# A change to a kernel

A Trainium2 kernel in raw Bass. Each change is traced through the code before it is run; then its result is given, and at the end why.

## The inputs

The reference program's inputs, by name, type and shape:

~~~text
L0_attn_a_hidden_states: float32 [2, 2048, 256]
L0_attn_a_Wq: float32 [256, 256]
L0_attn_a_Wk: float32 [256, 256]
L0_attn_a_Wv: float32 [256, 256]
L0_attn_a_Wc: float32 [256, 256]
L0_attn_a_terrace_mix: float32 [64]
L0_attn_a_index_decays: float32 [16, 64]
L0_attn_a_mega_decays: float32 [16]
L0_attn_b_w_gate: float32 [256, 4]
L0_attn_b_w_q: float32 [256, 128]
L0_attn_b_w_k: float32 [4, 256, 128]
L0_attn_b_w_v: float32 [4, 256, 256]
L0_attn_b_w_gk1: float32 [4, 256, 16]
L0_attn_b_w_gk2: float32 [4, 16, 128]
L0_attn_b_b_gk: float32 [4, 128]
L0_attn_b_w_ks: float32 [256, 128]
L0_attn_b_w_vs: float32 [256, 256]
L0_attn_b_w_gk1s: float32 [256, 16]
L0_attn_b_w_gk2s: float32 [16, 128]
L0_attn_b_b_gks: float32 [128]
L0_attn_b_w_g: float32 [256, 256]
L0_attn_b_w_o: float32 [256, 256]
L0_attn_b_norm_w: float32 [64]
L0_ffn_gate_w: float32 [16, 256]
L0_ffn_w_gate: float32 [16, 256, 128]
L0_ffn_w_up: float32 [16, 256, 128]
L0_ffn_w_down: float32 [16, 128, 256]
L0_ffn_ws_gate: float32 [256, 128]
L0_ffn_ws_up: float32 [256, 128]
L0_ffn_ws_down: float32 [128, 256]
~~~

## The kernel

This version passes the check below. Parts that the changes do not touch are left out, as marked.

~~~python
import numpy as np
import concourse.bass as bass
from concourse import mybir
from contextlib import ExitStack
F32 = mybir.dt.float32
BF16 = mybir.dt.bfloat16
U32 = mybir.dt.uint32
ALU = mybir.AluOpType
ACT = mybir.ActivationFunctionType
AX = mybir.AxisListType
ds = bass.ds
P = 128
B, L, D = 2, 2048, 256
T = B * L
KC = D // P
NT = L // P
LN_EPS = 1e-5
H, DH, SEG = 16, 16, 64
R = L // SEG
# ... lines 20 to 22 left out
CW = 512
EV = DH + 1
# ... lines 25 to 27 left out
SLOTS = 6
class Mem:
    def __init__(self, nc, ctx, tag):
        self.nc, self.ctx, self.tag = nc, ctx, tag
        self.sems = []
        ctx.callback(self.clear)
    def sb(self, name, shape, dt=F32):
        return self.ctx.enter_context(self.nc.sbuf_tensor(self.tag + name, shape, dt))
    def ps(self, name, shape, dt=F32):
        return self.ctx.enter_context(self.nc.psum_tensor(self.tag + name, shape, dt))
    def sem(self, name):
        self.sems.append(self.nc.alloc_semaphore(self.tag + name))
        return self.sems[-1]
    def clear(self):
        self.nc.clear_and_free_semaphores(self.sems)
# ... lines 43 to 48 left out
def make_identity(pool, ident, made):
    pool.memset(ident[:, :], 0.0).then_inc(made, 1)
    pool.wait_ge(made, 1)
    pool.affine_select(out=ident[:, :], in_=ident[:, :], compare_op=ALU.not_equal, fill=1.0, base=0,
# ... lines 53 to 59 stand in the diff
        W = G * P
        NS = T // W
# ... lines 62 to 81 stand in the diff
        p_k = [m.ps(f"k{j}", [P, 2, D]) for j in range(2)]
        tmix, dec = m.sb("tmix", [P, 1]), m.sb("dec", [P, H])
        lam, lam_raw = m.sb("lam", [R, H]), m.sb("lam_raw", [R, H])
        gap, gap_i = m.sb("gap", [R, R]), m.sb("gap_i", [R, R], mybir.dt.int32)
        cin, cmade, s_lam, cdone, cut, spread = (m.sem(k) for k in ("const_in", "const_made", "lam", "const_done", "cut", "spread"))
        w_in, made, ones_set = m.sem("w_in"), m.sem("made"), m.sem("ones_set")
        x_in = [m.sem(f"x_in{n}") for n in range(NS)]
        s_stat, s_var, s_varied, s_rstd, s_nb, s_hn = (m.sem(k) for k in ("stat", "var", "varied", "rstd", "nbias", "hn"))
        s_gate, s_T1 = m.sem("gate_exp"), m.sem("gate_sum")
        s_T, s_hT, s_qk, s_full = (m.sem(k) for k in ("T", "hT", "qk", "full"))
# ... lines 92 to 99 stand in the diff
        def _(sp):
            for n in range(NS):
                if n:
                    sp.dma_start(x_s[:, n, :, :], x[n * W:(n + 1) * W, :].rearrange("(t p) d -> p t d", p=P)
                                 ).then_inc(x_in[n], 16)
                else:
# ... lines 106 to 110 left out
                    sp.dma_start(lam_raw[:, :], mega_decays.to_broadcast([R, H])).then_inc(cin, 16)
# ... lines 112 to 114 left out
            for n in range(NS):
                b, st, u = n // NSB, n % NSB, n % 2
                if n == NSB + 1:
                    for v in range(2):
                        sp.wait_ge(stored[0][v], NSB // 2 * 6 * 16)
                    sp.wait_ge(tok_out[0], NSB * 16)
                    slot = 0
                    for lo, hi in Q_PARTS:
                        for p in range(lo, hi):
                            sp.dma_start(sq[slot * DH:(slot + 1) * DH, 0, :], q_parts[p, 0:DH, :]).then_inc(head_in, 16)
                            slot += 1
                if n == NSB + 2:
                    slot = 0
                    for p, reps in enumerate(K_REPS):
                        for _ in range(reps):
                            sp.dma_start(sk[slot * DH:(slot + 1) * DH, 0, :], k_parts[p, 0:DH, :]).then_inc(head_in, 16)
                            slot += 1
                    sp.dma_start(kh[:, 0, :], k_tok[0, :, :]).then_inc(head_in, 16)
                    sp.dma_start(vh[:, 0, :], v_tok[0, :, :]).then_inc(head_in, 16)
                    sp.dma_start(vs[0:SEG, 0, EV:NT * EV], v_tok[0, SEG:P, 0:(NT - 1) * EV]).then_inc(head_in, 16)
                    sp.dma_start(vs[SEG:P, 0, :], v_tok[0, 0:SEG, :]).then_inc(head_in, 16)
                for i, j in enumerate(ORDER):
# ... lines 137 to 149 stand in the diff
                        sp.dma_start(decay[j * R:(j + 1) * R, :, :], decay[0:R, :, :]).then_inc(spread, 16)
                if st % 2:
                    t0, t1 = (st - 1) * G, (st + 1) * G
# ... lines 153 to 167 stand in the diff
            pool.memset(ident[:, :], 0.0).then_inc(made, 1)
            pool.wait_ge(made, 2)
            pool.affine_select(out=ident[:, :], in_=ident[:, :], compare_op=ALU.not_equal, fill=1.0, base=0,
                               pattern=[[-1, P]], channel_multiplier=1).then_inc(made, 1)
            pool.memset(eid[:, :, :], 0.0).then_inc(cmade, 1)
# ... lines 173 to 187 left out
            pool.tensor_copy(identb[:, :], ident[:, :]).then_inc(made, 1)
            for z in range(2):
                ins = pool.tensor_copy(mask[:, z, :].rearrange("p (s c) -> p s c", s=2),
                                       mask32[:, :].unsqueeze(1).to_broadcast([P, 2, TW]))
            ins.then_inc(made, 1)
# ... lines 193 to 210 stand in the diff
                                       pattern=[[0, H], [1, R]], channel_multiplier=-1).then_inc(cut, 1)
            pool.wait_ge(g_p2, 2 * NS)
        @block.vector
        def _(dve):
# ... lines 215 to 240 left out
            nc.vector.reciprocal(tw[:, :], tw_1[:, :])
            for n in range(NS):
                u = n % 2
                if n >= 2:
# ... lines 245 to 270 stand in the diff
        def _(act):
            def normalise(n):
                act.wait_ge(s_nb, n + 1)
                if n:
                    act.wait_ge(s_T, n * KC)
                for t in range(G):
                    ins = nc.scalar.activation(hn[:, t, :], x_s[:, n, t, :], ACT.Identity, bias=nbias[:, n, t:t + 1],
                                               scale=rstd[:, n, t:t + 1])
                ins.then_inc(s_hn, 1)
            def keep_turned(n):
                for k in range(KC):
# ... lines 282 to 284 left out
                    nc.scalar.copy(hT[:, n % 2, k, :], p_T[k][:, :]).then_inc(s_hT, 1)
            def keep_full(n, i):
                j = ORDER[i]
                act.wait_ge(s_qk, 4 * n + i + 1)
# ... lines 289 to 307 stand in the diff
            nc.scalar.activation(tw_e[:, :], tmix[:, :], ACT.Exp, scale=-1.0).then_inc(s_gate, 1)
            for u in range(2):
                nc.scalar.activation(eid[u * SEG:(u + 1) * SEG, :, u], dec[u * SEG:(u + 1) * SEG, :],
# ... lines 311 to 314 left out
            for h in range(H):
                nc.scalar.activation(decay[0:R, h, :], gap[:, :], ACT.Exp, scale=lam[:, h:h + 1]).then_inc(cdone, 1)
# ... lines 317 to 330 left out
        def _(pe):
# ... lines 332 to 340 left out
            def dims(n, i):
# ... lines 342 to 344 left out
                for k in range(KC):
                    ins = nc.tensor.matmul(p_qk[v % 3][:, :], wqk_s[:, j // 2, k, j % 2 * P:(j % 2 + 1) * P],
                                           hT[:, n % 2, k, :], start=(k == 0), stop=(k == KC - 1))
                ins.then_inc(s_qk, 1)
            def values(n, i):
                if n or i:
                    pe.wait_ge(s_vv, 2 * n + i)
                for t in range(2):
                    at = (2 * i + t) * P
                    for k in range(KC):
                        ins = nc.tensor.matmul(p_v[:, t, :], hT[:, n % 2, k, at:at + P], wv_s[:, k, :], start=(k == 0),
                                               stop=(k == KC - 1))
                ins.then_inc(s_v, 1)
            def turn_keys(n, i):
                pe.wait_ge(s_full, 4 * n + 2)
                if n:
                    pe.wait_ge(s_kk, 2 * (n - 1) + i + 1)
                for t in range(2):
# ... lines 363 to 369 stand in the diff
            for n in range(NS):
                pe.wait_ge(s_hT, (n + 1) * KC)
                for i in range(4):
# ... lines 373 to 379 left out
CH = 1024
NQ = 4
KK = 3
# ... lines 383 to 391 stand in the diff
        NG = NHEAD * NQ
        PAD = R - 2
        NB = CH // P
# ... lines 395 to 398 left out
        def blocks(q):
            every = [(s, j, c0, w) for s, t in enumerate(QUADS[q]) for j, (c0, w) in enumerate(chunks(t))]
            small = [[b for b in every if b[3] == w] for w in sorted({b[3] for b in every if b[3] <= CW})]
# ... lines 402 to 408 stand in the diff
            return g // NQ * UH + first[g % NQ] + k
        def unit_end(g):
            return unit(g, 0) + 1 + len(units[g % NQ])
        e_at = [P * t * (t - 1) // 2 for t in range(NT)]
        kvo = m.sb("kvo", [P, NT, KVW])
        E = m.sb("E", [P, P * NT * (NT - 1) // 2 + 4 * P])
        Tt = m.sb("Tt", [P, NQ, NQ, TW])
        TTs = m.sb("TTs", [P, 2, NQ * P])
        mn, rs = m.sb("mn", [P, NQ, NQ, KK]), m.sb("rs", [P, NQ, NQ, KK])
        top, diff = m.sb("top", [P, 2, NQ]), m.sb("diff", [P, 2, NQ, KK])
        f, fr = m.sb("f", [P, NQ, NQ, KK]), m.sb("fr", [P, NQ, KK])
        half = m.sb("half", [P, NQ, P // 2])
# ... lines 421 to 427 left out
        S = [m.ps(f"S{j}", [P, CH]) for j in range(NS_B)]
        pcs = m.ps("pcs", [P, CW])
        M = m.ps("M", [P, CW])
        s_ready = m.sem("ready")
# ... lines 432 to 439 left out
        s_TT, s_TTs, s_O, s_invt, s_Y = m.sem("TT"), m.sem("TTs"), m.sem("OT"), m.sem("inv_t"), m.sem("Y")
        s_P, s_pc, s_pT, s_pTs = m.sem("pcs_mm"), m.sem("pcs_copy"), m.sem("pcsT_mm"), m.sem("pcsT_copy")
        s_kvo, s_KV, s_kvr, s_K2 = m.sem("kvo"), m.sem("KV"), m.sem("kvr"), m.sem("K2")
        s_own, kvc_in, s_keep = m.sem("own"), m.sem("kvc_in"), m.sem("keep")
# ... lines 444 to 447 left out
        def _(sp):
            def load_qk(n):
                u, slot = n % 2, 0
                for lo, hi in Q_PARTS:
                    for part in range(lo, hi):
                        sp.dma_start(sq[slot * DH:(slot + 1) * DH, u, :],
                                     q_parts[part, n * DH:(n + 1) * DH, :]).then_inc(qk_in[u], 16)
                        slot += 1
                slot = 0
                for part, reps in enumerate(K_REPS):
                    for _ in range(reps):
                        sp.dma_start(sk[slot * DH:(slot + 1) * DH, u, :],
                                     k_parts[part, n * DH:(n + 1) * DH, :]).then_inc(qk_in[u], 16)
                        slot += 1
            def load_kv(n):
                u = n % 2
                sp.dma_start(kh[:, u, :], k_tok[n, :, :]).then_inc(kv_in[u], 16)
                sp.dma_start(vh[:, u, :], v_tok[n, :, :]).then_inc(kv_in[u], 16)
                sp.dma_start(vs[0:SEG, u, EV:NT * EV], v_tok[n, SEG:P, 0:(NT - 1) * EV]).then_inc(kv_in[u], 16)
                sp.dma_start(vs[SEG:P, u, :], v_tok[n, 0:SEG, :]).then_inc(kv_in[u], 16)
            load_qk(1)
            load_kv(1)
# ... lines 470 to 475 stand in the diff
                    load_kv(n + 2)
                sp.wait_ge(s_kvn, n + 1)
                sp.dma_start(kv_dram[n, :, :, :].rearrange("d r e -> r d e"),
                             kvn[:, n % 2, :].rearrange("r (d e) -> r d e", d=DH)).then_inc(kv_out[n % 2], 16)
                if n == H + 1:
                    for u in range(2):
                        sp.wait_ge(kv_out[u], 16 * (n // 2 + 1))
                    sp.dma_start(kvc[:, :, :, :], kv_dram[0:H, :, :, :].rearrange("(j h) d r e -> (h d) j r e", j=KC)
                                 ).then_inc(kvc_in, 16)
                    sp.dma_start(q0[:, :, :], q_full[:, 0:4 * P].rearrange("(k p) t -> p k t", k=KC)).then_inc(ahead, 16)
                    sp.dma_start(x0[:, :, :], rows(x, 0, 4)).then_inc(ahead, 16)
                    sp.dma_start(wc_s[:, :, :], wc).then_inc(ahead, 16)
            sp.wait_ge(ahead, 48)
            for u in range(2):
                sp.wait_ge(kv_out[u], 16 * (NHEAD // 2))
# ... lines 491 to 498 stand in the diff
            def differences(g):
                pool.wait_ge(s_top, g + 1)
                pool.tensor_tensor(diff[:, g % 2, :, :], mn[:, g % NQ, :, :],
                                   top[:, g % 2, :].unsqueeze(2).to_broadcast([P, NQ, KK]), ALU.subtract
                                   ).then_inc(s_diff, 1)
            def totals(g):
# ... lines 505 to 507 left out
                pool.tensor_tensor(fr[:, :, :], f[:, q, :, :], rs[:, q, :, :], ALU.mult).then_inc(s_w, 1)
# ... lines 509 to 512 left out
            def shares(g):
# ... lines 514 to 521 left out
                pool.tensor_tensor(c2[:, g % 2, :, :, PAD:PAD + 2],
                                   fi[:, :, :].unsqueeze(3).to_broadcast([P, NQ, KK, 2]),
                                   eid[:, h, :].unsqueeze(1).unsqueeze(1).to_broadcast([P, NQ, KK, 2]),
                                   ALU.mult).then_inc(s_c2, 1)
            def diag_sums(g):
# ... lines 527 to 534 left out
                    pool.tensor_tensor(half[:, :, 0:w], half[:, :, 0:w], half[:, :, w:2 * w], ALU.add).then_inc(s_half, 1)
                    step += 1
                pool.wait_ge(s_half, step)
                pool.tensor_tensor(rs[:, g % NQ, :, 0], half[:, :, 0], half[:, :, 1], ALU.add).then_inc(s_ds, 1)
# ... lines 539 to 544 stand in the diff
                        pool.wait_ge(s_KV, n)
                k3 = kh[:, u, :].rearrange("p (t d) -> p t d", t=NT)
                v3 = vh[:, u, :].rearrange("p (t e) -> p t e", t=NT)
                for t in range(t0, t1):
                    ins = pool.tensor_tensor(kvo[:, t, 0:DH * DH].rearrange("p (d e) -> p d e", d=DH),
                                             k3[:, t, :].unsqueeze(2).to_broadcast([P, DH, DH]),
                                             v3[:, t, 0:DH].unsqueeze(1).to_broadcast([P, DH, DH]), ALU.mult)
                if t1 == NT:
# ... lines 553 to 570 left out
            pool.memset(own[:, :, :], 1.0).then_inc(s_own, 1)
# ... lines 572 to 588 left out
        def _(act):
            act.wait_ge(s_ready, 1)
# ... lines 591 to 614 left out
            def keep_pcs(n):
# ... lines 616 to 618 left out
                nc.scalar.copy(pcs_s[:, :], pcs[:, :]).then_inc(s_pc, 1)
            def keep_pcsT(n):
# ... lines 621 to 623 left out
                nc.scalar.copy(pcsT[:, :], M[:, :]).then_inc(s_pTs, 1)
            def keep_kvr(n):
# ... lines 626 to 628 left out
                nc.scalar.copy(kvr[:, :], M[:, 0:KVW]).then_inc(s_kvr, 1)
            window_exps(0)
            for k in range(1, 1 + len(units[0])):
                exps(0, k)
            for g in range(NG):
                n, q = divmod(g, NQ)
# ... lines 635 to 640 stand in the diff
                        if n and k == last and q == 0:
                            keep_pcs(n - 1)
                        if n and k == 4 and q == 1:
                            keep_pcsT(n - 1)
# ... lines 645 to 651 left out
        def _(dve):
            nc.vector.tensor_scalar(keep[:, :], tw[:, :], 1.0 / SCALE, -1.0 / SCALE, ALU.mult, ALU.add).then_inc(s_keep, 1)
            dve.wait_ge(s_ready, 1)
# ... lines 655 to 698 left out
            def normalise(n):
                u = n % 2
                dve.wait_ge(s_K2, n + 1)
                nc.vector.tensor_scalar(den[:, :], M[0:R, DH * DH:KVW], NOISE_EPS, None, ALU.add).then_inc(s_den, 1)
# ... lines 703 to 709 left out
            for k in range(1, 1 + len(units[0])):
                minima(0, k)
            tops(0)
            for g in range(NG):
# ... lines 714 to 721 left out
                window_minima(g + 1)
                for k in range(1, 1 + len(units[(g + 1) % NQ])):
                    minima(g + 1, k)
                    if k == 1:
# ... lines 726 to 732 stand in the diff
                tops(g + 1)
            dve.wait_ge(s_keep, 1)
            normalise(NHEAD - 1)
        @block.tensor
        def _(pe):
            def window(g):
# ... lines 739 to 744 left out
                for b in range(2):
                    for x in STRIPS:
                        nc.tensor.matmul(S[v % NS_B][x, b * CW:b * CW + 2 * TW], identb[:, x],
                                         mask[:, 1 if q == 0 and b == 0 else 0, :], start=True, stop=True)
# ... lines 749 to 790 left out
            def values(g):
# ... lines 792 to 795 left out
                if g == 0:
                    pe.wait_ge(s_ready, 3)
# ... lines 798 to 852 left out
            def decayed(n):
                pe.wait_ge(s_kvr, n + 1)
                pe.wait_ge(s_Y, min(n * NQ + NQ + 4, NG))
                nc.tensor.matmul(M[0:R, 0:KVW], decay[:, n % H, :], kvr[:, :], start=True, stop=True).then_inc(s_K2, 1)
# ... lines 857 to 862 left out
            def next_scores(g, k):
                if g + 1 < NG and k <= len(units[(g + 1) % NQ]):
                    scores(g + 1, k)
            for g in range(NG):
# ... lines 867 to 870 left out
                next_scores(g, 1)
                turned(g)
                next_scores(g, 2)
                sums_of(g - 1, 0, (0, 1))
                sums_of(g - 1, 2, (0,))
# ... lines 876 to 883 stand in the diff
                next_scores(g, 5)
                if n and q == 1:
                    turn_pcs(n - 1)
# ... lines 887 to 894 left out
def phase_merge(nc, x, q_full, Y, kvc, q0, x0, wc_s, kv_dram, own, state, keep, hx, K):
    with ExitStack() as ctx:
        m = Mem(nc, ctx, "mg_")
        G = 2
        W = G * P
# ... lines 900 to 902 left out
        ident = m.sb("ident", [P, P])
# ... lines 904 to 912 left out
        varied, half, rstd, shift, nbias = (m.sb(k, [P, NR]) for k in ("varied", "half", "rstd", "shift", "nbias"))
        s_stat, s_var, s_rstd, s_hn = (m.sem(k) for k in ("stat", "var", "rstd", "hn"))
        made, kv_in = m.sem("made"), m.sem("kv_in")
        q_in, x_in = ([m.sem(f"{k}{c}") for c in range(NS // 2)] for k in ("q_in", "x_in"))
        s_state, s_lin, s_y, s_T, s_yT, s_zmm, s_z = (m.sem(k) for k in ("state", "lin", "y", "T", "yT", "zmm", "z"))
# ... lines 918 to 934 left out
        def _(pool):
            pool.memset(ident[:, :], 0.0).then_inc(made, 1)
# ... lines 937 to 965 left out
        def _(act):
            for n in range(NS):
# ... lines 968 to 970 left out
                nc.scalar.copy(yT[:, n % 2, :, :], p_T[n % 2][:, :, :]).then_inc(s_yT, 1)
# ... lines 972 to 979 left out
        def _(dve):
# ... lines 981 to 995 left out
            def stats_of(k):
                dve.wait_ge(s_z, 2 * k + 2)
                for a in range(k * 4, (k + 1) * 4):
                    nc.vector.bn_stats(stats[:, a, :], Y[:, a, :]).then_inc(s_stat, 1)
# ... lines 1000 to 1055 left out
NE, MH, TOPK = 16, 128, 2
ROUTE_SCALE = 2.5
MIN_SUM = 1e-20
NTT = T // P
# ... lines 1060 to 1064 left out
def phase_moe(nc, acc, tw, gate, w_gu, w_down, xs, yb, memory_rows, x_out, tag, hx, K):
    with ExitStack() as ctx:
        m = Mem(nc, ctx, tag)
        I32 = mybir.dt.int32
        G = 4
        W = G * P
        NS = T // W
        NB = 6
# ... lines 1073 to 1078 left out
        ident = m.sb("ident", [P, P])
# ... lines 1080 to 1092 left out
        varied, half = m.sb("varied", [P, NTT]), m.sb("half", [P, NTT])
        hT = m.sb("hT", [P, 2, KC, W])
# ... lines 1095 to 1107 left out
        before, step_at = m.sb("before", [P, NE]), m.sb("step_at", [P, NE])
# ... lines 1109 to 1126 left out
        s_stat, s_var, s_rstd, s_hn = (m.sem(k) for k in ("stat", "var", "rstd", "hn"))
        s_T, s_hT, s_log, s_ex, s_chain = (m.sem(k) for k in ("T", "hT", "log", "ex", "chain"))
# ... lines 1129 to 1138 left out
        s_mix, stored, blanked, cleared = m.sem("mix"), m.sem("stored"), m.sem("blanked"), m.sem("cleared")
# ... lines 1140 to 1148 left out
        def _(sp):
# ... lines 1150 to 1185 left out
            sp.wait_ge(stored, NTS * 16)
# ... lines 1187 to 1242 left out
        def _(act):
# ... lines 1244 to 1254 left out
            for n in range(NS):
                u = n % 2
                for k in range(KC):
# ... lines 1258 to 1260 left out
                    nc.scalar.copy(hT[:, u, k, :], p_T[k][:, :]).then_inc(s_hT, 1)
# ... lines 1262 to 1275 left out
            for t in range(NTILE + 1):
                if t < NTILE:
# ... lines 1278 to 1280 left out
                    nc.scalar.copy(xT[:, t % 2, :, :].rearrange("p k t -> p (k t)"), p_T[t % 2][:, 0:D]).then_inc(s_xTs, 1)
# ... lines 1282 to 1286 left out
            for i in range(NTS if x_out is not None else 0):
                act.wait_ge(s_mix, (i + 1) * TG * TOPK)
                act.dma_start(rows(x_out, i * TG * P, TG), acc[:, i * TG:(i + 1) * TG, :]).then_inc(stored, 16)
        @block.vector
        def _(dve):
# ... lines 1292 to 1313 left out
            for n in range(NS):
                u = n % 2
                t0, t1 = n * G, (n + 1) * G
# ... lines 1317 to 1338 left out
                nc.vector.tensor_copy(hx[:, t0:t1, D + 1], idx_f[:, :, 1]).then_inc(s_e2, 1)
# ... lines 1340 to 1361 left out
                nc.vector.tensor_copy(slot[:, t0:t1, :], slot_f[:, :, :]).then_inc(s_slot, 1)
# ... lines 1363 to 1386 left out
            nc.vector.tensor_scalar(spread[:, 0, :], ident[:, :], pe_j[:, 0:1], None, ALU.mult).then_inc(s_spread, 1)
# ... lines 1388 to 1391 left out
            nc.vector.tensor_scalar(spread[:, 1, :], ident[:, :], row_j[:, 0:1], None, ALU.mult).then_inc(s_spread, 1)
# ... lines 1393 to 1433 left out
        def _(pe):
# ... lines 1435 to 1529 left out
            def turn_h(t):
# ... lines 1531 to 1533 left out
                nc.tensor.transpose(bank[2 + t % 2][:, 0:P], hd[:, t % 2, :], ident[:, :]).then_inc(s_hT2, 1)
# ... lines 1535 to 1557 left out
GH, GK, GV = 4, 32, 64
# ... lines 1559 to 1561 left out
def phase_route(nc, acc, tw_f, yb, w_gate, gx, hT_dram, tw_dram, weights, w_gk1t, w_gk2, w12):
    with ExitStack() as ctx:
        m = Mem(nc, ctx, "rt_")
        I32 = mybir.dt.int32
        G = 4
        W = G * P
        NS = T // W
        NB = 5
        SETS = ((0, 1), (1, 3), (3, 5), (5, NS))
        ident = m.sb("ident", [P, P])
# ... lines 1572 to 1575 left out
        half = m.sb("half", [P, NTT])
# ... lines 1577 to 1583 left out
        hT = m.sb("hT", [P, 2, KC, W])
# ... lines 1585 to 1610 left out
        def _(sp):
# ... lines 1612 to 1625 left out
            for n in range(NS):
                t0 = first_tile(n)
# ... lines 1628 to 1690 left out
        def _(act):
            act.wait_ge(made, 14)
            def front(n):
                t0 = first_tile(n)
# ... lines 1695 to 1699 left out
            def keep(n):
# ... lines 1701 to 1720 left out
        def _(dve):
            dve.wait_ge(made, 14)
            def stats_of(n):
                u, t0 = n % NB, first_tile(n)
# ... lines 1725 to 1745 left out
            for n in range(NS):
                t0, t1 = first_tile(n), first_tile(n) + G
# ... lines 1748 to 1867 left out
def phase_gla(nc, gx, hT_dram, wq, wk, wv, w12, bg, yb, o_dram, ident, later, won, wo, nw):
    with ExitStack() as ctx:
        m = Mem(nc, ctx, "gl_")
        U = 4
        UP = U * P
# ... lines 1873 to 1877 left out
        NSTATE = B * NM + B
        BLOCKS = (4, 8, 16, 32, 64)
        BASE, TOP = 0, len(BLOCKS) + 1
# ... lines 1881 to 1892 left out
        hT = m.sb("hT", [P, 2, KC, U, P])
# ... lines 1894 to 1896 left out
        X, Y = m.sb("X", [P, 2, TOP + 1, UP]), m.sb("Y", [P, 2, TOP + 1, UP])
# ... lines 1898 to 1904 left out
        state = m.sb("state", [P, NSTATE, GV])
        ysb = m.sb("ysb", [P, NY, 2, D])
        bd, hmask = m.sb("bd", [P, 2, 2, GH, GV]), m.sb("hmask", [P, GH, 1])
        S = m.ps("S", [P, GH, 512])
        O = m.ps("O", [P, 512])
        GB = [m.ps(f"GB{j}", [P, 512]) for j in range(3)]
        def part(lo, width):
# ... lines 1912 to 1928 left out
        def shared(a):
            return a % (B + 1) == B
        def own(a):
# ... lines 1932 to 2068 left out
        def _(act):
            def rows_T(a):
                if shared(a):
                    return
                for j in range(2):
                    act.wait_ge(s_T, 2 * own(a) + j + 1)
# ... lines 2075 to 2108 left out
            def carry(a, levels):
                z = a % 2
                for i in levels:
# ... lines 2112 to 2119 left out
                    x0 = X[:, z, l, :].rearrange("p (n r) -> p n r", r=2 * s)
                    x1 = X[:, z, l + 1, :].rearrange("p (n r) -> p n r", r=2 * s)
                    nc.scalar.copy(x1[:, :, 0:s], x0[:, :, 0:s]).then_inc(s_Xc, 1)
# ... lines 2123 to 2128 left out
            def keep_far(i, p):
# ... lines 2130 to 2132 left out
                nc.scalar.copy(A[0:BK, p, :, :, BK:P], far_at[0:BK, :, :, :]).then_inc(s_far, 1)
# ... lines 2134 to 2140 left out
            def keep_kE(i):
# ... lines 2142 to 2144 left out
                nc.scalar.copy(kE[:, :, :].rearrange("p u k -> p (u k)"), O[:, :]).then_inc(s_kE, 1)
            def keep_y(i, p):
# ... lines 2147 to 2153 left out
                nc.scalar.copy(ysb[:, q % NY, :, :].rearrange("p v n -> p (v n)"), O[:, :]).then_inc(s_y, 1)
# ... lines 2155 to 2190 left out
        def _(dve):
# ... lines 2192 to 2201 left out
            def decay_sums(a):
                dve.wait_ge(s_gate, 3 * a + 3)
                nc.vector.scalar_tensor_tensor(g[:, :], zb[:, :], 0.0, ln[:, :], ALU.min, ALU.subtract).then_inc(s_g, 1)
# ... lines 2205 to 2212 left out
            def block_sums(a):
# ... lines 2214 to 2216 left out
                nc.vector.tensor_tensor(r[:, :].rearrange("p (n r) -> p n r", r=4),
                                        c4[:, :, 3:4].to_broadcast([P, UP // 4, 4]), c4, ALU.subtract).then_inc(s_r, 1)
                dve.wait_ge(s_d, 3 * a + 2)
                nc.vector.scalar_tensor_tensor(d4[:, :, 3], g4[:, :, 3], FLOOR, d4[:, :, 2], ALU.max, ALU.add).then_inc(s_d, 1)
            def base(a):
# ... lines 2222 to 2233 left out
                nc.vector.tensor_tensor(Y[:, z, 0, :], GB[1][:, :], eN[:, :], ALU.mult).then_inc(s_base, 1)
                nc.vector.tensor_tensor(Y[:, z, 1, :], GB[1][:, :], eR[:, :], ALU.mult).then_inc(s_base, 1)
            def carry(a, levels):
                z = a % 2
                for i in levels:
# ... lines 2239 to 2251 left out
                    x0 = X[:, z, l, :].rearrange("p (n r) -> p n r", r=2 * s)
# ... lines 2253 to 2257 left out
            def place(p, s):
                l, n = MASKED.index(s), BK // (2 * s)
                mask = masks_b[:, l, :].bitcast(U32).rearrange("p (n r) -> p n r", r=2 * s)[:, :, s:2 * s]
# ... lines 2261 to 2317 left out
        def _(pe):
# ... lines 2319 to 2337 left out
            def gate(a):
                if shared(a):
                    pe.wait_ge(turned[a % 2], (a // (B + 1) // 2 + 1) * 64)
                else:
                    pe.wait_ge(s_hTe, 2 * own(a) + 2)
# ... lines 2343 to 2501 left out
def phase_final(nc, acc, hT_dram, o_dram, yb, ident, wg, won, tw, hT, hx):
    with ExitStack() as ctx:
        m = Mem(nc, ctx, "fn_")
        G = 4
        W = G * P
        NS = T // W
        NB = 3
        half = m.sb("half", [P, G * GH])
        stats, mv = m.sb("stats", [P, G, 6]), m.sb("mv", [P, G, 2])
        varied, rstd, shift, nbias = (m.sb(k, [P, G]) for k in ("varied", "rstd", "shift", "nbias"))
        s_stat, s_var, s_rstd, s_hn = (m.sem(k) for k in ("stat", "var", "rstd", "hn"))
        o = m.sb("o", [P, NB, G, D])
        yin = m.sb("yin", [P, NB, G, TOPK * D])
        sq, silu = m.sb("sq", [P, 2, G * D]), m.sb("silu", [P, 2, G * D])
# ... lines 2516 to 2523 left out
        s_g, s_silu, s_mix, s_sq, s_gated, s_inv, s_y = (
            m.sem(k) for k in ("g", "silu", "mix", "sq", "gated", "inv", "y"))
# ... lines 2526 to 2530 left out
        def _(sp):
            def load(n):
# ... lines 2533 to 2545 left out
                sp.dma_start(o[:, u, :, :], rows(o_dram, n * W, G)).then_inc(o_in[u], 16)
# ... lines 2547 to 2571 left out
        def _(act):
# ... lines 2573 to 2588 left out
            for n in range(NS):
                for k in range(KC):
# ... lines 2591 to 2593 left out
                    nc.scalar.copy(yT[:, k, :], p_T[:, k, :]).then_inc(s_yT, 1)
# ... lines 2595 to 2697 left out
def build(nc, a, ctx):
    def scratch(name, shape, dt=F32):
        return nc.dram_tensor(name, shape, dt).ap()
    q_parts, k_parts = scratch("q_parts", [3, B * D, L], BF16), scratch("k_parts", [3, B * D, L], BF16)
    q_full = scratch("q_full", [D, T])
    k_tok, v_tok = scratch("k_tok", [B * H, P, NT * DH]), scratch("v_tok", [B * H, P, NT * EV])
    kv_dram = scratch("kv_sums", [B * H, DH, R, DH])
    whole = ctx.enter_context
    Y = whole(nc.sbuf_tensor("stream", [P, B * NT, D], F32))
    tw = whole(nc.sbuf_tensor("stream_tw", [P, NTT, TOPK], F32))
    with ExitStack() as shared:
        gate_w = shared.enter_context(nc.sbuf_tensor("am_gate", [P, 1], F32))
        eid = shared.enter_context(nc.sbuf_tensor("am_eid", [P, H, 2], F32))
        decay = shared.enter_context(nc.sbuf_tensor("am_decay", [P, H, R], F32))
        sq = shared.enter_context(nc.sbuf_tensor("am_sq", [SLOTS * DH, 2, L], BF16))
        sk = shared.enter_context(nc.sbuf_tensor("am_sk", [SLOTS * DH, 2, L], BF16))
        kh = shared.enter_context(nc.sbuf_tensor("am_kh", [P, 2, NT * DH], F32))
        vh = shared.enter_context(nc.sbuf_tensor("am_vh", [P, 2, NT * EV], F32))
        vs = shared.enter_context(nc.sbuf_tensor("am_vs", [P, 2, NT * EV], F32))
# ... lines 2717 to 2733 stand in the diff
        hx = shared.enter_context(nc.sbuf_tensor("m1_rows", [P, NTT, XW], F32))
        phase_merge(nc, a["x"], q_full, Y, kvc, q0, x0, wc_s, kv_dram, own, state, keep, hx, 4)
        phase_moe(nc, Y, tw, a["f_gate"], a["f_wgu"], a["f_wd"], xs, yb, gx, None, "m1_", hx, 4)
    with ExitStack() as shared:
        def tile(name, shape):
            return shared.enter_context(nc.sbuf_tensor("ready_" + name, shape, F32))
        ident, wg, won = tile("ident", [P, P]), tile("wg", [P, KC, D]), tile("won", [P, KC, D])
        wo, nw = tile("wo", [P, KC, D]), tile("nw", [P, 1])
        tw_b, hT = tile("tw_b", [P, NTT, TOPK]), tile("hT", [P, 2, KC, 4 * P])
        with ExitStack() as kept:
            def early(name, shape):
                return kept.enter_context(nc.sbuf_tensor("ready_" + name, shape, F32))
# ... lines 2746 to 2758 left out
def kernel(**inputs):
# ... lines 2760 to 2765 left out
    def part(prefix):
# ... lines 2767 to 2803 left out
~~~

## The check

Each version is built for the chip and then run in the instruction-level simulator with its race detector on. The run must end, and the outputs must be finite and agree with the reference within bounds. A version can fail by a data race, a semaphore race, a deadlock, NaN or inf, wrong values, a read of memory that it has not written, or a refusal by the build. The simulator fills memory that was never written with NaN and refuses most reads of bytes that still belong to an earlier tile.

## Change 1, to the kernel above

~~~diff
--- before.py
+++ after.py
@@ -53,7 +53,7 @@
                        pattern=[[-1, P]], channel_multiplier=1).then_inc(made, 1)
 def phase_project(nc, x, wq, wk, wv, q_parts, k_parts, q_full, k_tok, v_tok, terrace_mix, index_decays, mega_decays,
                   tw, eid, decay, stream, sq, sk, kh, vh, vs,
-                  ident, identb, mask):
+                  ident, identb, mask, last_tok, last_parts):
     with ExitStack() as ctx:
         m = Mem(nc, ctx, "pj_")
         G = 4
@@ -62,20 +62,23 @@
         NSB = L // W
         ORDER = (2, 3, 0, 1)
         TW = SEG + P
+        vv, kk, part, full = [None] * 2, [None] * 2, [None] * 2, [None] * 2
+        vv[1], kk[1] = m.sb("vv1", [P, H, NT * EV]), m.sb("kk1", [P, H, NT * DH])
+        part[1] = m.sb("part1", [P, 4, 3, W], BF16)
         mask32 = m.sb("mask32", [P, TW])
         wqk_s = m.sb("wqk", [P, 2, KC, D])
         wv_s = m.sb("wv", [P, KC, D])
+        hn = m.sb("hn", [P, G, D])
+        hT = m.sb("hT", [P, 2, KC, W])
+        full[1] = m.sb("full1", [P, 4, W])
+        full[0], part[0] = m.sb("full0", [P, 4, W]), m.sb("part0", [P, 4, 3, W], BF16)
+        vv[0], kk[0] = m.sb("vv0", [P, H, NT * EV]), m.sb("kk0", [P, H, NT * DH])
         x_s = stream[:, :, :].rearrange("p (n t) d -> p n t d", t=G)
         stats, mv = m.sb("stats", [P, NS, G, 6]), m.sb("mv", [P, NS, G, 2])
         varied, rstd, nbias = m.sb("varied", [P, NS, G]), m.sb("rstd", [P, NS, G]), m.sb("nbias", [P, NS, G])
         power = m.sb("power", [P, G])
         tw_e, tw_1 = m.sb("tw_e", [P, 1]), m.sb("tw_1", [P, 1])
-        hn = m.sb("hn", [P, G, D])
-        hT = m.sb("hT", [P, 2, KC, W])
-        full = m.sb("full", [P, 2, 4, W])
-        part = m.sb("part", [P, 2, 4, 3, W], BF16)
         rest = m.sb("rest", [P, 2, 4, W])
-        kk, vv = m.sb("kk", [P, B, H, NT * DH]), m.sb("vv", [P, B, H, NT * EV])
         p_T = [m.ps(f"T{k}", [P, W]) for k in range(KC)]
         p_qk = [m.ps(f"qk{j}", [P, W]) for j in range(3)]
         p_v = m.ps("v", [P, 2, D])
@@ -92,8 +95,8 @@
         s_v, s_vv, s_kT, s_kk = (m.sem(k) for k in ("v", "vv", "kT", "kk"))
         s_c0, s_r, s_c1, s_p2 = (m.sem(k) for k in ("cast0", "rest", "cast1", "part2"))
         g_r, g_p2 = m.sem("pool_rest"), m.sem("pool_part2")
-        stored = [[m.sem(f"stored{b}{u}") for u in range(2)] for b in range(B)]
-        tok_out = [m.sem(f"tok_out{b}") for b in range(B)]
+        stored = [[m.sem(f"stored{b}{u}") if b + u < B else last_parts for u in range(2)] for b in range(B)]
+        tok_out = [m.sem("tok_out0"), last_tok]
         head_in, first_in = m.sem("head_in"), [m.sem(f"first_in{t}") for t in range(G)]
         block = ctx.enter_context(nc.Block())
         @block.sync
@@ -137,13 +140,13 @@
                     dst, half = (q_parts, k_parts)[j // 2], j % 2 * P
                     if j < 2:
                         sp.wait_ge(s_full, 4 * n + i + 1)
-                        sp.dma_start(q_full[half:half + P, n * W:(n + 1) * W], full[:, u, j, :]).then_inc(stored[b][u], 16)
+                        sp.dma_start(q_full[half:half + P, n * W:(n + 1) * W], full[u][:, j, :]).then_inc(stored[b][u], 16)
                         sp.wait_ge(g_p2, 2 * n + j + 1)
                         sp.wait_ge(s_c1, 4 * n + i + 1)
                     else:
                         sp.wait_ge(s_p2, 2 * n + j - 1)
                     sp.dma_start(dst[:, b * D + half:b * D + half + P, st * W:(st + 1) * W].rearrange("s p t -> p s t"),
-                                 part[:, u, j, :, :]).then_inc(stored[b][u], 16)
+                                 part[u][:, j, :, :]).then_inc(stored[b][u], 16)
                 if n == 2:
                     sp.wait_ge(cut, 1)
                     for j in range(1, P // R):
@@ -153,15 +156,14 @@
                     sp.wait_ge(s_vv, 2 * n + 2)
                     sp.wait_ge(s_kk, 2 * n + 2)
                     sp.dma_start(v_tok[b * H:(b + 1) * H, :, t0 * EV:t1 * EV].rearrange("h p n -> p h n"),
-                                 vv[:, b, :, t0 * EV:t1 * EV]).then_inc(tok_out[b], 16)
+                                 vv[b][:, :, t0 * EV:t1 * EV]).then_inc(tok_out[b], 16)
                     sp.dma_start(k_tok[b * H:(b + 1) * H, :, t0 * DH:t1 * DH].rearrange("h p n -> p h n"),
-                                 kk[:, b, :, t0 * DH:t1 * DH]).then_inc(tok_out[b], 16)
+                                 kk[b][:, :, t0 * DH:t1 * DH]).then_inc(tok_out[b], 16)
             sp.wait_ge(spread, 16 * (P // R - 1))
             sp.wait_ge(head_in, 16 * (2 * SLOTS + 4))
-            for b in range(B):
-                sp.wait_ge(tok_out[b], NSB * 16)
-                for u in range(2):
-                    sp.wait_ge(stored[b][u], NSB // 2 * 6 * 16)
+            sp.wait_ge(tok_out[0], NSB * 16)
+            for b, u in ((0, 0), (0, 1), (1, 0)):
+                sp.wait_ge(stored[b][u], NSB // 2 * 6 * 16)
         @block.gpsimd
         def _(pool):
             pool.memset(power[:, :], -0.5).then_inc(made, 1)
@@ -193,18 +195,19 @@
             pool.wait_ge(made, 8)
             pool.memset(mask[:, 1, 0:SEG], MASKED).then_inc(made, 1)
             pool.wait_ge(cmade, 2)
-            pool.memset(vv[:, :, :, :].rearrange("p b h (t e) -> p (b h) t e", e=EV)[:, :, :, DH:EV], 1.0
-                        ).then_inc(ones_set, 1)
+            for b in range(B):
+                ins = pool.memset(vv[b][:, :, :].rearrange("p h (t e) -> p h t e", e=EV)[:, :, :, DH:EV], 1.0)
+            ins.then_inc(ones_set, 1)
             for n in range(NS):
                 u = n % 2
                 for j in range(2):
                     pool.wait_ge(s_c0, 4 * n + j + 3)
-                    pool.tensor_tensor(rest[:, u, j, :], full[:, u, j, :], part[:, u, j, 0, :], ALU.subtract).then_inc(g_r, 1)
+                    pool.tensor_tensor(rest[:, u, j, :], full[u][:, j, :], part[u][:, j, 0, :], ALU.subtract).then_inc(g_r, 1)
                 if n + 2 < NS:
                     scale_of(n + 2)
                 for j in range(2):
                     pool.wait_ge(s_c1, 4 * n + j + 3)
-                    pool.tensor_tensor(part[:, u, j, 2, :], rest[:, u, j, :], part[:, u, j, 1, :], ALU.subtract).then_inc(g_p2, 1)
+                    pool.tensor_tensor(part[u][:, j, 2, :], rest[:, u, j, :], part[u][:, j, 1, :], ALU.subtract).then_inc(g_p2, 1)
                 if n == 0:
                     pool.wait_ge(cdone, 2 + H)
                     pool.affine_select(out=decay[0:R, :, :], in_=decay[0:R, :, :], compare_op=ALU.is_gt, fill=0.0, base=0,
@@ -245,26 +248,26 @@
                     dve.wait_ge(stored[(n - 2) // NSB][u], ((n - 2) % NSB // 2 + 1) * 6 * 16)
                 for i, j in ((0, 2), (1, 3)):
                     dve.wait_ge(s_full, 4 * n + i + 1)
-                    nc.vector.tensor_copy(part[:, u, j, 0, :], full[:, u, j, :]).then_inc(s_c0, 1)
+                    nc.vector.tensor_copy(part[u][:, j, 0, :], full[u][:, j, :]).then_inc(s_c0, 1)
                 for i, j in ((0, 2), (1, 3)):
                     dve.wait_ge(s_c0, 4 * n + i + 1)
-                    nc.vector.tensor_tensor(rest[:, u, j, :], full[:, u, j, :], part[:, u, j, 0, :], ALU.subtract
+                    nc.vector.tensor_tensor(rest[:, u, j, :], full[u][:, j, :], part[u][:, j, 0, :], ALU.subtract
                                             ).then_inc(s_r, 1)
                 for i, j in ((0, 2), (1, 3)):
                     dve.wait_ge(s_r, 2 * n + i + 1)
-                    nc.vector.tensor_copy(part[:, u, j, 1, :], rest[:, u, j, :]).then_inc(s_c1, 1)
+                    nc.vector.tensor_copy(part[u][:, j, 1, :], rest[:, u, j, :]).then_inc(s_c1, 1)
                 for i, j in ((2, 0), (3, 1)):
                     dve.wait_ge(s_full, 4 * n + i + 1)
-                    nc.vector.tensor_copy(part[:, u, j, 0, :], full[:, u, j, :]).then_inc(s_c0, 1)
+                    nc.vector.tensor_copy(part[u][:, j, 0, :], full[u][:, j, :]).then_inc(s_c0, 1)
                 for i, j in ((0, 2), (1, 3)):
                     dve.wait_ge(s_c1, 4 * n + i + 1)
-                    nc.vector.tensor_tensor(part[:, u, j, 2, :], rest[:, u, j, :], part[:, u, j, 1, :], ALU.subtract
+                    nc.vector.tensor_tensor(part[u][:, j, 2, :], rest[:, u, j, :], part[u][:, j, 1, :], ALU.subtract
                                             ).then_inc(s_p2, 1)
                 if n + 2 < NS:
                     stats_of(n + 2)
                 for i, j in ((2, 0), (3, 1)):
                     dve.wait_ge(g_r, 2 * n + j + 1)
-                    nc.vector.tensor_copy(part[:, u, j, 1, :], rest[:, u, j, :]).then_inc(s_c1, 1)
+                    nc.vector.tensor_copy(part[u][:, j, 1, :], rest[:, u, j, :]).then_inc(s_c1, 1)
                 if n + 2 < NS:
                     shift_of(n + 2)
         @block.scalar
@@ -289,19 +292,19 @@
                 if n >= 2 and i == 0:
                     act.wait_ge(stored[(n - 2) // NSB][n % 2], ((n - 2) % NSB // 2 + 1) * 6 * 16)
                     act.wait_ge(s_kT, 2 * (n - 2) + 2)
-                nc.scalar.activation(full[:, n % 2, j, :], p_qk[(4 * n + i) % 3][:, :], ACT.Copy,
+                nc.scalar.activation(full[n % 2][:, j, :], p_qk[(4 * n + i) % 3][:, :], ACT.Copy,
                                      scale=-SCALE if j < 2 else 1.0).then_inc(s_full, 1)
             def keep_v(n, i):
                 b, t0 = n // NSB, n % NSB * G + 2 * i
                 act.wait_ge(s_v, 2 * n + i + 1)
                 if n == 0 and i == 0:
                     act.wait_ge(ones_set, 1)
-                nc.scalar.copy(vv[:, b, :, :].rearrange("p h (t e) -> p t h e", e=EV)[:, t0:t0 + 2, :, 0:DH],
+                nc.scalar.copy(vv[b][:, :, :].rearrange("p h (t e) -> p t h e", e=EV)[:, t0:t0 + 2, :, 0:DH],
                                p_v[:, :, :].rearrange("p t (h e) -> p t h e", h=H)).then_inc(s_vv, 1)
             def keep_k(n, i):
                 b, t0 = n // NSB, n % NSB * G + 2 * i
                 act.wait_ge(s_kT, 2 * n + i + 1)
-                nc.scalar.copy(kk[:, b, :, :].rearrange("p h (t e) -> p t h e", e=DH)[:, t0:t0 + 2, :, :],
+                nc.scalar.copy(kk[b][:, :, :].rearrange("p h (t e) -> p t h e", e=DH)[:, t0:t0 + 2, :, :],
                                p_k[i][:, :, :].rearrange("p t (h e) -> p t h e", h=H)).then_inc(s_kk, 1)
             act.wait_ge(cin, 80)
             act.wait_ge(cmade, 2)
@@ -363,7 +366,7 @@
                     at = (2 * i + t) * P
                     for half in range(2):
                         ins = nc.tensor.transpose(p_k[i][:, t, half * P:(half + 1) * P],
-                                                  full[:, n % 2, 2 + half, at:at + P], ident[:, :])
+                                                  full[n % 2][:, 2 + half, at:at + P], ident[:, :])
                 ins.then_inc(s_kT, 1)
             turn(0)
             pe.wait_ge(w_in, 48)
@@ -383,9 +386,11 @@
 QUADS = [(i, 7 - i, 8 + i, NT - 1 - i) for i in range(NQ)]
 MISSING = 3.0e38
 def phase_attend(nc, q_parts, k_parts, k_tok, v_tok, tw, eid, decay, sq, sk, kh, vh, vs, ident, identb, mask, Y, kv_dram, x, q_full, wc, kvc,
-                 q0, x0, wc_s, own, state, keep):
+                 q0, x0, wc_s, own, state, keep, last_tok, last_parts):
     with ExitStack() as ctx:
         m = Mem(nc, ctx, "at_")
+        m.sems += [last_tok, last_parts]
+        LAST_TOK, LAST_PARTS = L // CW * 16, L // CW // 2 * 6 * 16
         TW = SEG + P
         KVW = DH * DH + 1
         NHEAD = B * H
@@ -402,7 +407,8 @@
             paired = [pair for pair in small if len(pair) == 2]
             alone = [[b] for b in every if not any(b in pair for pair in paired)]
             return alone + paired
-        units = [blocks(q) for q in range(NQ)]
+        ORDERS = ((0, 1, 3, 2), (4, 2, 1, 3, 0), (3, 2, 4, 1, 0), (1, 0, 2, 3))
+        units = [[blocks(q)[i] for i in ORDERS[q]] for q in range(NQ)]
         first = [sum(1 + len(u) for u in units[:q]) for q in range(NQ + 1)]
         UH = first[NQ]
         def unit(g, k):
@@ -470,6 +476,9 @@
             for n in range(NHEAD):
                 if n + 2 < NHEAD:
                     sp.wait_ge(s_S, (n + 1) * UH)
+                    if n + 2 == H:
+                        sp.wait_ge(last_parts, LAST_PARTS)
+                        sp.wait_ge(last_tok, LAST_TOK)
                     load_qk(n + 2)
                     sp.wait_ge(s_O, (n + 1) * NQ)
                     sp.wait_ge(s_kvo, n + 1)
@@ -491,8 +500,7 @@
         @block.gpsimd
         def _(pool):
             pool.memset(mn[:, :, :, :], MISSING)
-            pool.memset(rs[:, :, :, :], 0.0)
-            pool.memset(kvo[:, :, DH * DH:KVW], 1.0).then_inc(s_ready, 1)
+            pool.memset(rs[:, :, :, :], 0.0).then_inc(s_ready, 1)
             pool.memset(c2[:, :, :, :, :], 0.0).then_inc(s_ready, 1)
             pool.memset(vs[0:SEG, :, 0:EV], 0.0).then_inc(s_ready, 1)
             pool.wait_ge(s_ready, 3)
@@ -539,6 +547,11 @@
             def products(n, t0, t1):
                 u = n % 2
                 if t0 == 0:
+                    if n == 0:
+                        pool.wait_ge(last_parts, LAST_PARTS)
+                        pool.wait_ge(last_tok, LAST_TOK)
+                        pool.memset(kvo[:, :, DH * DH:KVW], 1.0).then_inc(s_ready, 1)
+                        pool.wait_ge(s_ready, 4)
                     if n:
                         pool.wait_ge(kv_in[u], (n // 2 + u) * KV_LOADS)
                     if n:
@@ -635,6 +648,8 @@
                 if g + 1 < NG:
                     window_exps(g + 1)
                     factors(g)
+                    if g == 0:
+                        act.wait_ge(last_parts, LAST_PARTS)
                     last = len(units[(g + 1) % NQ])
                     for k in range(1, 1 + last):
                         exps(g + 1, k)
@@ -726,7 +741,7 @@
                         keep_transposed(g)
                     if k == 3:
                         outputs(g)
-                    if k == 4:
+                    if k == len(units[(g + 1) % NQ]):
                         inverses(g)
                     if n and k == 4 and q == 3:
                         normalise(n - 1)
@@ -876,8 +891,8 @@
                 next_scores(g, 3)
                 values(g)
                 sums_of(g - 1, 1, (0, 1))
+                next_scores(g, 4)
                 sums_of(g - 1, 2, (1,))
-                next_scores(g, 4)
                 sums_of(g - 1, 3, (0,))
                 if n and q == 3:
                     decayed(n - 1)
@@ -2717,17 +2732,19 @@
         ident = shared.enter_context(nc.sbuf_tensor("am_ident", [P, P], F32))
         identb = shared.enter_context(nc.sbuf_tensor("am_identb", [P, P], BF16))
         mask = shared.enter_context(nc.sbuf_tensor("am_mask", [P, 2, 2 * (SEG + P)], BF16))
+        keep = shared.enter_context(nc.sbuf_tensor("am_keep", [P, 1], F32))
+        last_tok, last_parts = nc.alloc_semaphore("am_last_tok"), nc.alloc_semaphore("am_last_parts")
         phase_project(nc, a["x"], a["a_wq"], a["a_wk"], a["a_wv"], q_parts, k_parts, q_full, k_tok, v_tok, a["a_mix"],
-                      a["a_index_decays"], a["a_mega_decays"], gate_w, eid, decay, Y, sq, sk, kh, vh, vs, ident, identb, mask)
+                      a["a_index_decays"], a["a_mega_decays"], gate_w, eid, decay, Y, sq, sk, kh, vh, vs, ident, identb, mask, last_tok,
+                      last_parts)
         kvc = shared.enter_context(nc.sbuf_tensor("am_kvc", [P, KC, R, DH], F32))
         q0 = shared.enter_context(nc.sbuf_tensor("am_q0", [P, KC, 4 * P], F32))
         x0 = shared.enter_context(nc.sbuf_tensor("am_x0", [P, 4, D], F32))
         wc_s = shared.enter_context(nc.sbuf_tensor("am_wc", [P, KC, D], F32))
         own = shared.enter_context(nc.sbuf_tensor("am_own", [P, HH, DH], F32))
         state = shared.enter_context(nc.sbuf_tensor("am_state", [P, 2, KC, 2 * P // SEG, HH, DH], F32))
-        keep = shared.enter_context(nc.sbuf_tensor("am_keep", [P, 1], F32))
         phase_attend(nc, q_parts, k_parts, k_tok, v_tok, gate_w, eid, decay, sq, sk, kh, vh, vs, ident, identb, mask, Y,
-                     kv_dram, a["x"], q_full, a["a_wc"], kvc, q0, x0, wc_s, own, state, keep)
+                     kv_dram, a["x"], q_full, a["a_wc"], kvc, q0, x0, wc_s, own, state, keep, last_tok, last_parts)
         xs, yb = scratch("expert_rows", [HOME + P, XW]), scratch("expert_out", [T, TOPK * D])
         gx, hT_dram = scratch("memory_rows", [B * NM * CAP, XW]), scratch("hT", [KC, P, T])
         tw_dram, o_dram = scratch("memory_weights", [P, NTT * TOPK]), scratch("o_shared", [T, D])
~~~

### Trace

**1. Hunks in order.**
- `phase_project` gains `last_tok, last_parts`. `vv`, `kk`, `part` and `full` split per half; `vv1, kk1, part1` come first and `full1` comes after `hT`.
- `stored[1][1]` becomes `last_parts` and `tok_out[1]` becomes `last_tok`.
- All stores, copies and transposes are renamed to match. SP's tail drops its waits on those two semaphores. The ones memset splits in two.
- `phase_attend` appends both semaphores to `m.sems` and adds two constants. `units` is permuted by `ORDERS`.
- SP waits before `load_qk(16)`. The `kvo` memset moves into `products(0, 0, ..)`, and ACT waits at g == 0.
- `inverses(g)` moves to the last k. `next_scores(g, 4)` moves ahead of `sums_of(g - 1, 2, (1,))`.
- `keep` is allocated before project.

**2. Semaphore totals.** NSB = 4 and NS = 8. `b + u < B` holds for (0,0), (0,1) and (1,0), so only (1,1) maps to `last_parts`. It serves slabs 5 and 7. Each slab issues four part stores and two `q_full` stores, so the total is 2·6·16 = 192. `LAST_PARTS` = 4 // 2 · 96 = 192. `last_tok` receives two DMAs at st = 1 and two at st = 3, which is 64, and `LAST_TOK` = 4·16 = 64. Both waits demand every increment, so no partial DMA completion can satisfy them. At n = 7 DVE and ACT wait for `stored[1][1]` ≥ 96. Slab 7's stores need slab 7's own data, which follows that wait, so only slab 5 can meet 96.

**3. What is still being read at project's end.** Possible readers are the DMAs out of `vv1`, `kk1`, `part1` and `full1`. SP still waits on `tok_out[0]` and three `stored`, which covers `vv0`, `kk0`, `part0` and `full0`. Offsets from the shared base are:
- `vv1` 16·16·17·4 = 17408, so 0..17408
- `kk1` to 33792
- `part1` (4·3·512·2 = 12288) to 46080
- `mask32` 768 to 46848, `wqk` to 50944, `wv` to 52992, `hn` to 57088, `hT` to 65280
- `full1` 65280..73472

**4. What attend puts there.** `kvc` 4096, `q0` 4096, `x0` 4096 and `wc_s` 2048 reach 14336. With HH = 8 (its definition is not printed; H // KC fits the `kvc` rearrange), `own` takes 512 and reaches 14848, and `state` takes 8192 and reaches 23040. `kvo` is 16·257·4 = 16448, so it ends at 39488. `E` is 15872 floats = 63488 bytes, so it ends at 102976. Everything after `E` lies above `full1`. The overlaps are therefore `kvc/q0/x0/wc_s/own/state` with `vv1` and partly `kk1`, `kvo` with `kk1/part1`, and `E` with `part1` and `full1`.

**5. Does ACT write `E` too early?** `part1` covers `E` floats 0..1648. `full1` covers (65280 − 39488)/4 = 6448 up to 8496. Group 0 has tiles 0, 7, 8 and 15, and `e_at` gives 2688..3584, 3584..4608 and 13440..15360, with tile 0 empty. Neither window is hit, whatever the order in `ORDERS[0]`. Group 1 starts with tile 1 at 0..128, and tile 11 (group 3) starts at 7040. `if g == 0: act.wait_ge(last_parts, LAST_PARTS)` stands before `exps(1, k)`, and later trips inherit it. `window_exps(1)` precedes that wait and its body is left out. `Tt` and the 4·P tail of `E` (15360 on) both lie outside the windows.

**6. `kvo`.** The ones memset now follows both waits, and `pool.wait_ge(s_ready, 4)` keeps the products behind its completion. `s_ready` gets 1 from `rs`, then `c2` and `vs` make 3, and `kvo` makes 4. Does `wait_ge(s_ready, 1)` still cover `mn`? Each Q7 core works through its own instructions in order, and an instruction completes when all eight are done, so `rs` completing implies `mn`. PE's wait for 3 still means `c2` and `vs`. The `kvo` ones reach any consumer of the final `s_kvo` increment, which Pool issues after the wait for 4. The memset happens once, and products overwrite only columns 0:256.

**7. DMA-filled buffers.** `kvc`, `q0`, `x0` and `wc_s` are loaded at n == H + 1 = 17, after SP's waits at n = 14. `keep` is written by DVE at once, before any wait, but it now lives below `vv1`. `own` sits inside `vv1`, and `pool.memset(own...)` is printed without its neighbours; whether `products(0, ..)` has run before it is in lines 553 to 570, left out. No printed line shows it early. The writer of `state` is not printed either.

**8. DRAM.** Stores still running write batch 1 only: `q_parts` and `k_parts` rows 256 up, `k_tok[16:32]`, `v_tok[16:32]` and `q_full` columns of slab 7. Heads 1 to 15 read batch 0, which was waited on in project. Head 16 is loaded at n = 14, where `n + 2 == H` brings both waits before `load_qk` and `load_kv`. `q0` reads columns 0..512, slab 0. This closes.

**9. `ORDERS`.**
- Tiles (0,7,8,15) give blocks 896, 1024, 1024 and 896: 4 units.
- (1,6,9,14) give six blocks with one 128 pair: 5 units.
- (2,5,10,13) give six with one 256 pair: 5 units.
- (3,4,11,12) give six with two pairs: 4 units.

The tuples have lengths 4, 5, 5 and 4, and each is a permutation. `first` and `UH` keep their values.

**10. Can the moved `inverses` lock?** It moves only where the next group has 5 units, so q = 0 and 1. It then follows `minima(g + 1, 5)`, which needs PE's `next_scores(g, 5)`. Ahead of that on PE stand, among others, `values(g)`, most of the sums of g − 1 and `decayed`. `decayed(n-1)` waits `s_Y` ≥ 4n + 4, which is the current group, but only at q = 3. There the next group has 4 units and `inverses` stays at k = 4, ahead of `normalise`. At q = 1 `turn_pcs` follows `next_scores(g, 5)`, so DVE can reach `inverses` first. ACT's `keep_pcsT` at k == 4 stands after exps 4. The S count is not printed, but 8 banks less `pcs` and `M` leave three S tiles of two banks, so score unit 5 needs exps 2 only. No cycle appears.

**11. Earlier `next_scores(g, 4)`.** It reuses unit 1's S slot, needing exps and minima of (g + 1, 1), which ACT and DVE reach without `sums_of(g - 1, 2, (1,))` as far as printed lines show.

**12. Space and lifetime.** The split keeps project's total, and `keep` adds a few bytes there. Project totals about 206500 of about 212,800 bytes: 60352 shared, 144128 for the listed buffers and `rest`, and about 2 KB of small ones. Two more semaphores stay held through attend. They are cleared at its exit, after SP has waited on their full totals. The renamed operands keep their engines, memories and dtypes.

**13. Weighing.** The riskiest new access is ACT writing `E` over `part1`/`full1` with stores in flight. Group 0's tile offsets and `act.wait_ge(last_parts, LAST_PARTS)` close it, and Pool's two waits close `kvo`. What remains are the unseen placement of the `own` memset, the unprinted writer of `state` and the left-out body of `window_exps`. The forecast is a pass.

Verdict before the run: it passes the check (chance of passing: 83 in 100).

### Result

The version passed the check. It also gave the right result on a Trainium2 chip.

## Why change 1 passed

A near version failed with a data race:

~~~text
RaceCondition: Single-core race (core 0)
WRITE(at_E) without proper synchronization with prior op READ(pj_full1) that updates am_last_parts to 144, but this WRITE only waited on am_last_parts >= 96. The prior op is SDMA packets on HWDGE queue of SP (qSPDynamicHW) engines 0,1,2,3,4,5,6,7,8,9,10,11,12,13,14,15 (#88 on engine 0).
Prior Instruction I-209 :  SP DMACopy wait:S[pj_full]>=31 out=[dt.float32@q_full_set+3584:[[4096, 128], [1, 512]]] in=[dt.float32@pj_full1_set:[[2048, 128], [1, 512]]] queue=qSPDynamicHW mode=Copy oob_is_err=True cce_op=AluOpType.bypass single_packet=False ant_dge_precooked=True  update:S[am_last_parts]+=16
[cut]
~~~

From that version to this one:

~~~diff
--- before.py
+++ after.py
@@ -70,4 +70,5 @@
         wv_s = m.sb("wv", [P, KC, D])
         hn = m.sb("hn", [P, G, D])
+        hT = m.sb("hT", [P, 2, KC, W])
         full[1] = m.sb("full1", [P, 4, W])
         full[0], part[0] = m.sb("full0", [P, 4, W]), m.sb("part0", [P, 4, 3, W], BF16)
@@ -78,5 +79,4 @@
         power = m.sb("power", [P, G])
         tw_e, tw_1 = m.sb("tw_e", [P, 1]), m.sb("tw_1", [P, 1])
-        hT = m.sb("hT", [P, 2, KC, W])
         rest = m.sb("rest", [P, 2, 4, W])
         p_T = [m.ps(f"T{k}", [P, W]) for k in range(KC)]
~~~

The riskiest access is ACT's first writes of `E` while the last stores still read `full1`. `exps(0, k)` runs before the group loop, so `if g == 0: act.wait_ge(last_parts, LAST_PARTS)` covers only later groups. For group 0, placement alone protects it.

In this version `hT = m.sb("hT", [P, 2, KC, W])` (8192 bytes) stands before `full1`. `full1` then starts 65280 bytes above the base of project's buffers. `E` starts at 39488, so `full1` covers `E` floats 6448 to 8496. Group 0 writes tiles 7, 8 and 15: floats 2688 to 4608 and 13440 to 15360. `part1` reaches only float 1648.

In the near version `hT` came later. `full1` lay at 57088 to 65280, floats 4400 to 6448, and tile 8 (3584 to 4608) hit it. The message names a write of `at_E` against the `pj_full1` read that takes `am_last_parts` to 144. That is slab 7's first `q_full` store: 96 + 3·16. The writer had waited only for 96, which is ACT's slab 7 wait in project. The message does not print the writing instruction; it is likely `exps(0, k)` for tile 8.

The rule comes from the message: bytes that a DMA on SP's queue reads need a wait that covers its completion before a compute engine rewrites them. The DMA page agrees that only the full increment shows completion.

The trace in hindsight. The forecast was right. Step 5 decided it: it placed `full1` at floats 6448 to 8496 and group 0's tiles outside, using the offsets of steps 3 and 4, which recount correctly. Step 2's 96 is the count in the message, and its six stores for each slab fit the message's 144; the message does not print 192. The result settles for the simulator the placement of `own`, the unprinted writer of `state` and the body of `window_exps`, all resting on left-out lines. HH = 8 and the three S tiles were inferred from unprinted definitions, and the moved `next_scores(g, 4)` rested partly on left-out bodies.

To carry over. When a phase's final DMA wait moves into the next phase, lay both phases' buffers out in bytes and check every write issued before the new wait, prologue calls included. Where only placement separates them, the allocation order is part of the synchronization.
